# A change to a kernel

A Trainium2 kernel in raw Bass. Each change is traced through the code before it is run; then its result is given, and at the end why.

## The inputs

From the reference program:

~~~python
kernel_name = 'mk_xattn_ffn_d1_seqx_r4_cf50e4'
~~~

The reference program's inputs, by name, type and shape:

~~~text
x: float32 [2, 1024, 256]
ctx_1024: float32 [2, 77, 256]
mask_1xSxS2_ff0: float32 [1, 1024, 77]
L0_xattn_kernel_q: float32 [256, 256]
L0_xattn_bias_q: float32 [256]
L0_xattn_kernel_k: float32 [256, 256]
L0_xattn_bias_k: float32 [256]
L0_xattn_kernel_v: float32 [256, 256]
L0_xattn_bias_v: float32 [256]
L0_ffn_gate_w: float32 [256, 32]
L0_ffn_shared_gate_w: float32 [256, 512]
L0_ffn_shared_up_w: float32 [256, 512]
L0_ffn_shared_down_w: float32 [512, 256]
L0_ffn_routed_gate_w: float32 [32, 256, 512]
L0_ffn_routed_up_w: float32 [32, 256, 512]
L0_ffn_routed_down_w: float32 [32, 512, 256]
~~~

## The kernel

This version passes the check below. Parts that the changes do not touch are left out, as marked.

~~~python
from contextlib import ExitStack
import concourse.bass as bass
from concourse import mybir
ALU = mybir.AluOpType
ACT = mybir.ActivationFunctionType
AX = mybir.AxisListType
F32 = mybir.dt.float32
BF16 = mybir.dt.bfloat16
I32 = mybir.dt.int32
U32 = mybir.dt.uint32
P = 128
def build_cross_attention_moe(nc, x, ctx_in, mask, wq, bq, wk, bk, wv, bv, gate_w,
                              sh_gate_w, sh_up_w, sh_down_w, ex_gate_w, ex_up_w, ex_down_w, out):
    B, S, D = x.shape
    KV = ctx_in.shape[1]
    NE = gate_w.shape[1]
    FF = sh_gate_w.shape[1]
    T = B * S
    NT = T // P
    NTB = S // P
    NU = NT // 2
    KD = D // P
    KF = FF // P
    GT = 512
    NG = T // GT
# ... lines 26 to 48 stand in the diff
        def sem(name):
            return st.enter_context(nc.semaphore(name))
        bank = [st.enter_context(nc.psum_tensor(f"bank{i}", [P, 512], F32)) for i in range(8)]
        ident = sb("ident", [P, P])
        before = sb("before", [P, P], BF16)
        ones_bf = sb("ones_bf", [P, P], BF16)
# ... lines 55 to 64 stand in the diff
        def carve(parts, *shape):
            n = 1
            for s_ in shape:
                n *= s_
            a = taken[0]
            taken[0] += n
            assert taken[0] <= 2 * KF * GT
            view = h_place[0:parts, a:a + n]
            if len(shape) == 2:
                view = view.rearrange("p (a b) -> p a b", a=shape[0])
            return view
# ... lines 76 to 81 left out
        wqT = carve(P, KD, D)
        kT = carve(P, KD, B * KV)
        bq_wide = carve(P, KD, P)
        mask_sb = carve(P, NTB, KV)
        bq_row = sb("bq_row", [1, D])
        bk_row = sb("bk_row", [1, D])
        bv_row = sb("bv_row", [1, D])
        v_sb = sb("v_sb", [KV, B, D])
        qk = sb("qk", [P, KD, B * KV])
# ... lines 91 to 100 stand in the diff
        probs = sb("probs", [P, 6, KV])
# ... lines 102 to 105 left out
        mv2 = sb("mv2", [P, NT, 2])
# ... lines 107 to 109 left out
        shift1 = sb("shift1", [P, NT])
        rstd2 = sb("rstd2", [P, NT])
# ... lines 112 to 114 left out
        xnT = sb("xnT", [P, KD, T])
        gate_sb = sb("gate_sb", [P, KD, NE])
        top8 = sb("top8", [P, NT, 8])
        idx8 = sb("idx8", [P, NT, 8], U32)
        half_tanh = sb("half_tanh", [P, NT])
# ... lines 120 to 164 stand in the diff
        gate_in = sem("gate_in")
# ... lines 166 to 176 stand in the diff
        prep_pe = sem("prep_pe")
# ... lines 178 to 182 left out
        tA = sem("tA")
# ... lines 184 to 193 left out
        xn2_ready = sem("xn2_ready")
        tE = sem("tE")
# ... lines 196 to 198 left out
        tanh_ready = sem("tanh_ready")
# ... lines 200 to 216 stand in the diff
        h_ready = sem("h_ready")
        hT_done = sem("hT_done")
# ... lines 219 to 232 stand in the diff
            def load_expert(e, s):
                sp.dma_start(ring_gu[:, s, 0], ex_gate_w[bass.ds(e, 1)].rearrange("a (k p) f -> p (a k) f", p=P)).then_inc(gu_in[s], 16)
                sp.dma_start(ring_gu[:, s, 1], ex_up_w[bass.ds(e, 1)].rearrange("a (k p) f -> p (a k) f", p=P)).then_inc(gu_in[s], 16)
                sp.dma_start(ring_d[:, s], ex_down_w[bass.ds(e, 1)].rearrange("a (m p) d -> p (a m) d", p=P)).then_inc(d_in[s], 16)
            sp.dma_start(x1[:, 0:4], x_t[:, 0:4]).then_inc(x_in[0], 16)
            sp.dma_start(ctx_sb, ctx_in.rearrange("b k d -> k b d")).then_inc(ctx_w_in, 16)
            for dst, src in ((wk_sb, wk), (wq_sb, wq), (wv_sb, wv)):
                sp.dma_start(dst, src.rearrange("(k p) d -> p k d", p=P)).then_inc(ctx_w_in, 16)
            for dst, src in ((bq_row, bq), (bk_row, bk), (bv_row, bv)):
                sp.dma_start(dst[:], src.rearrange("(a d) -> a d", a=1)).then_inc(ctx_w_in, 16)
            sp.dma_start(mask_sb, mask[0].rearrange("(i p) k -> p i k", p=P)).then_inc(mask_in, 16)
            for g in range(1, 4):
                sp.dma_start(x1[:, 4 * g:4 * g + 4], x_t[:, 4 * g:4 * g + 4]).then_inc(x_in[g], 16)
            sp.dma_start(gate_sb[:], gate_w.rearrange("(k p) e -> p k e", p=P)).then_inc(gate_in, 16)
            sp.dma_start(shg[:], sh_gate_w.rearrange("(k p) f -> p k f", p=P)).then_inc(shared_in, 16)
            sp.dma_start(shu[:], sh_up_w.rearrange("(k p) f -> p k f", p=P)).then_inc(shared_in, 16)
# ... lines 249 to 268 stand in the diff
            def step(ins):
                steps[0] += 1
                ins.then_inc(pool_step, 1)
                pool.wait_ge(pool_step, steps[0])
            g_ = nc.gpsimd
            step(g_.memset(ident[:], 0.0))
            g_.affine_select(out=ident[:], in_=ident[:], compare_op=ALU.not_equal, fill=1.0, base=0,
                             pattern=[[-1, P]], channel_multiplier=1).then_inc(consts, 1)
            g_.memset(ones_row[:], 1.0).then_inc(consts, 1)
            step(g_.memset(power[:], -0.5))
            for g in range(4):
                a = 4 * g
                pool.wait_ge(ln1_stats, 4 * g + 4)
                step(g_.tensor_scalar(var1[:, a:a + 4], mv1[:, a:a + 4, 1], EPS, None, ALU.add))
                step(g_.tensor_tensor(rstd1[:, a:a + 4], var1[:, a:a + 4], power[:, 0:4], ALU.pow))
                step(g_.tensor_tensor(shift1[:, a:a + 4], mv1[:, a:a + 4, 0], rstd1[:, a:a + 4], ALU.mult))
                g_.tensor_scalar(shift1[:, a:a + 4], shift1[:, a:a + 4], -1.0, None, ALU.mult).then_inc(rstd1_ready, 1)
            g_.memset(ones_bf[:], 1.0).then_inc(consts, 1)
            step(g_.memset(before[:], 0.0))
            g_.affine_select(out=before[:], in_=before[:], compare_op=ALU.is_ge, fill=1.0, base=0,
# ... lines 289 to 299 stand in the diff
                a = 2 * u
                pool.wait_ge(ln2_stats, 2 * u + 2)
# ... lines 302 to 362 stand in the diff
            steps = [0]
            def step(ins):
                steps[0] += 1
                ins.then_inc(dve_step, 1)
                dve.wait_ge(dve_step, steps[0])
            def layer_stats(u, stats, mv, done):
                a = 2 * u
                steps[0] += 1
                v.bn_stats(stats[:, a], x1[:, a]).then_inc(dve_step, 1)
                step(v.bn_stats(stats[:, a + 1], x1[:, a + 1]))
                for i in (a, a + 1):
                    v.bn_aggr(mv[:, i], stats[:, i]).then_inc(done, 1)
            def stage_mask(u):
# ... lines 376 to 382 left out
                v.tensor_reduce(nmax[:, a:a + 2], probs[:, c:c + 2], AX.X, ALU.max, negate=True).then_inc(s_ready, 1)
            def stage_x1(u):
# ... lines 385 to 389 left out
                for j in (0, 1):
                    v.scalar_tensor_tensor(out=x1[:, a + j], in0=bank[3][:, j * D:(j + 1) * D],
                                           scalar=rsum[:, a + j:a + j + 1], in1=x1[:, a + j],
                                           op0=ALU.mult, op1=ALU.add).then_inc(x1_ready, 1)
# ... lines 394 to 406 stand in the diff
                dve.wait_ge(gate_ready, u + 1)
                for j in (0, 1):
                    g = bank[5][:, j * NE:(j + 1) * NE]
# ... lines 410 to 424 left out
            for b in range(B):
                v.tensor_tensor(mask_b[:, b], mask_sb,
                                bias_k[:, b * KV:(b + 1) * KV].rearrange("p (a k) -> p a k", a=1).to_broadcast([P, NTB, KV]),
                                ALU.add).then_inc(prep_dve, 1)
# ... lines 429 to 432 left out
            for t in range(2, NU + 6):
                if 0 <= t - 5 < NU:
                    stage_xn2(t - 5)
                if 0 <= t - 4 < NU:
                    stage_x1(t - 4)
                if 0 <= t - 6 < NU:
                    stage_top(t - 6)
# ... lines 440 to 446 stand in the diff
                            ALU.is_equal).then_inc(onehot_ready, 1)
            dve.wait_ge(onehot_ready, 1)
            dve.wait_ge(ranks_ready, 1)
            step(v.tensor_copy(tot, bank[7][:].rearrange("p (i e) -> p e i", e=NE)))
# ... lines 451 to 499 stand in the diff
                    dve.wait_ge(sh_silu, 2 * KF * it + n + 1)
                    v.tensor_tensor(h_s[:, g2, m], h_s[:, g2, m], bank[2 + n % 2][:], ALU.mult).then_inc(sh_h, 1)
                def shared_residual(w):
                    dve.wait_ge(sh_down, 4 * it + w + 1 + FREE_H)
                    rows = x1[:, bass.ds(2 * (4 * it + w), 2)]
                    v.tensor_tensor(rows, bank[4 + w % 2][:].rearrange(PARTS, t=2), rows, ALU.add).then_inc(residual_ready, 1)
# ... lines 506 to 511 left out
                shared_h(1, 2)
# ... lines 513 to 535 stand in the diff
            act.wait_ge(prep_pe, 2)
            a_.copy(wqT.rearrange("p k n -> p (k n)"), bank[7][:]).then_inc(prep_act, 1)
            act.wait_ge(prep_pe, 3)
# ... lines 539 to 549 stand in the diff
                if u >= 2:
                    act.wait_ge(logits_ready, u - 1)
                a_.copy(pairT[:, u % 2].rearrange("p j k c -> p (j k c)"), bank[0][:]).then_inc(pairT_ready, 1)
            def exponentials(u):
                act.wait_ge(s_ready, u + 1)
                for i in (2 * u, 2 * u + 1):
                    p_i = probs[:, 2 * (u % 3) + i % 2]
                    a_.activation(p_i, p_i, ACT.Exp, bias=nmax[:, i:i + 1],
                                  accum_out=psum_p[:, i:i + 1]).then_inc(p_ready, 1)
            def keep_probsT(u):
# ... lines 560 to 562 left out
                a_.copy(pT[:, u % 2].rearrange("p j c -> p (j c)"), bank[2][0:KV, 0:2 * P]).then_inc(pT_ready, 1)
            def keep_norm2T(u):
                act.wait_ge(tE, u + 1)
# ... lines 566 to 573 left out
            a_.copy(v_sb[:].rearrange("p k n -> p (k n)"), bank[3][0:KV, 0:B * D]).then_inc(prep_act, 1)
            act.wait_ge(prep_pe, 7)
            a_.mul(qk[:].rearrange("p k n -> p (k n)"), bank[2][:, 0:KD * B * KV], SCALE).then_inc(prep_act, 1)
            for t in range(1, NU + 8):
# ... lines 578 to 585 left out
                if 0 <= t - 3 < NU:
                    keep_probsT(t - 3)
                if 0 <= t - 7 < NU:
                    top_tanh(t - 7)
            with act.Fori(0, NG // 2) as it:
                for n in range(2 * KF):
                    act.wait_ge(sh_gu, 2 * KF * it + n + 1)
# ... lines 593 to 623 stand in the diff
            for s_, n in ((sh_h, FREE2), (sh_down, FREE_H), (y_ready, FREE1)):
                pe.sem_inc(s_, n)
            pe.wait_ge(consts, 2)
            pe.wait_ge(ctx_w_in, 16 * 7)
            for k in range(KD):
                for b in range(B):
                    c = (k * B + b) * KV
                    ins = te.transpose(bank[6][:, c:c + KV], ctx_sb[:, b, k * P:(k + 1) * P], ident[0:KV, 0:KV])
            ins.then_inc(prep_pe, 1)
            for dk in range(KD):
                for ik in range(KD):
                    ins = te.transpose(bank[7][:, dk * D + ik * P:dk * D + (ik + 1) * P],
                                       wq_sb[:, ik, dk * P:(dk + 1) * P], ident[:])
# ... lines 637 to 664 left out
            def transpose_pair(dst, src, a, done):
                for j in (0, 1):
                    for k in range(KD):
                        c = (j * KD + k) * P
                        ins = te.transpose(dst[:, c:c + P], src[:, a + j, k * P:(k + 1) * P], ident[:])
                ins.then_inc(done, 1)
            def norm_transposes(u):
# ... lines 672 to 678 stand in the diff
                    pe.wait_ge(s_ready, u)
                b = 2 * u // NTB
                for j in (0, 1):
                    for k in range(KD):
                        ins = te.matmul(bank[1][:, j * KV:(j + 1) * KV], pairT[:, u % 2, j, k],
# ... lines 684 to 692 left out
            def attend(u):
# ... lines 694 to 696 left out
                for j in (0, 1):
                    ins = te.matmul(bank[3][:, j * D:(j + 1) * D], pT[:, u % 2, j], v_sb[:, 2 * u // NTB],
                                    start=True, stop=True)
                ins.then_inc(av_ready, 1)
            def norm2_transposes(u):
# ... lines 702 to 708 stand in the diff
                    pe.wait_ge(top_ready, 2 * u)
                for j in (0, 1):
                    for k in range(KD):
                        ins = te.matmul(bank[5][:, j * NE:(j + 1) * NE], xnT[:, k, (2 * u + j) * P:(2 * u + j + 1) * P],
# ... lines 713 to 717 left out
            for t in range(1, NU + 6):
                if 0 <= t - 4 < NU:
                    attend(t - 4)
                if 0 <= t - 6 < NU:
                    gates(t - 6)
                if 0 <= t - 2 < NU:
                    logits(t - 2)
                if 0 <= t - 1 < NU:
                    norm_transposes(t - 1)
                if 0 <= t - 5 < NU:
                    norm2_transposes(t - 5)
# ... lines 729 to 744 stand in the diff
                    pe.wait_ge(sh_h, 2 * KF * it + n - 2 + 1 + FREE2)
                    tok = bass.ds((2 * it + g2) * GT, GT)
                    for w, b in ((shg, 0), (shu, 2)):
                        for k in range(KD):
                            ins = te.matmul(bank[b + n % 2][:], w[:, k, m * P:(m + 1) * P], xnT[:, k, tok],
                                            start=(k == 0), stop=(k == KD - 1))
                    ins.then_inc(sh_gu, 1)
                def shared_down(g2):
                    pe.wait_ge(sh_h, 2 * KF * it + KF * (g2 + 1) + FREE2)
                    for w in (2 * g2, 2 * g2 + 1):
                        if w >= 2:
                            pe.wait_ge(residual_ready, 4 * it + w - 1)
                        else:
                            pe.wait_ge(residual_ready, 4 * it)
                        for j in (0, 1):
                            c = (2 * (w - 2 * g2) + j) * P
                            for m in range(KF):
                                ins = te.matmul(bank[4 + w % 2][:, j * D:(j + 1) * D], h_s[:, g2, m, c:c + P],
# ... lines 763 to 768 left out
                shared_down(0)
# ... lines 770 to 789 stand in the diff
                        ins = te.matmul(bank[4][a * LW:(a + 1) * LW, 0:DH], hT[:, mp, mh * LW:(mh + 1) * LW],
                                        ring_d[:, s, m, a * DH:(a + 1) * DH],
# ... lines 792 to 813 stand in the diff
                    c0 = pe.value_load(chunk_first[0:1, bass.ds(e, 1)], min_val=0, max_val=MAX_CHUNKS - 1)
# ... lines 815 to 836 stand in the diff
        "L0_ffn_shared_gate_w", "L0_ffn_shared_up_w", "L0_ffn_shared_down_w",
        "L0_ffn_routed_gate_w", "L0_ffn_routed_up_w", "L0_ffn_routed_down_w"]
def kernel(**inputs):
# ... lines 840 to 849 left out
    shape = inputs["x"].shape
# ... lines 851 to 854 left out
~~~

## The check

Each version is built for the chip and then run in the instruction-level simulator with its race detector on. The run must end, and the outputs must be finite and agree with the reference within bounds. A version can fail by a data race, a semaphore race, a deadlock, NaN or inf, wrong values, a read of memory that it has not written, or a refusal by the build. The simulator fills memory that was never written with NaN and refuses most reads of bytes that still belong to an earlier tile.

## Change 1, to the kernel above

~~~diff
--- before.py
+++ after.py
@@ -26,23 +26,21 @@
     HALVES = 2
     LW = P // HALVES
     MAX_CHUNKS = NE + (T - NE) // LW
-    MAPS = MAX_CHUNKS + 1
+    MAX_PAIRS = (MAX_CHUNKS + 1) // 2
     FH, DH = FF // HALVES, D // HALVES
     RING = 8
-    NOWHERE = 2 * T
+    SORTED_RING = 4
     EPS = 1e-5
     SCALE = float(D) ** -0.5
     LOG_LW = LW.bit_length() - 1
     assert D == 256 and KD == 2 and GT == 4 * P and NE % RING == 0 and FF == 512
-    assert 2 * MAPS <= 512
+    assert 2 * MAX_PAIRS < P
     x_t = x.rearrange("b s d -> (b s) d").rearrange("(i p) d -> p i d", p=P)
-    out_rows = out.rearrange("b s d -> (b s) d")
-    scaled_rows = nc.dram_tensor("scaled_rows", [T, D], F32, kind="Internal").ap()
-    scaled_t = scaled_rows.rearrange("(i p) d -> p i d", p=P)
-    residual_rows = nc.dram_tensor("residual_rows", [T, D], F32, kind="Internal").ap()
-    residual_halves = residual_rows.rearrange("t (a d) -> (t a) d", a=HALVES)
-    out_halves = out_rows.rearrange("t (a d) -> (t a) d", a=HALVES)
-    residual_t = residual_rows.rearrange("(i p) d -> p i d", p=P)
+    out_t = out.rearrange("b s d -> (b s) d").rearrange("(i p) d -> p i d", p=P)
+    sorted_rows = nc.dram_tensor("sorted_rows", [T, D], F32, kind="Internal").ap()
+    sorted_t = sorted_rows.rearrange("(i p) d -> p i d", p=P)
+    slot_rows = nc.dram_tensor("slot_rows", [2 * MAX_PAIRS * LW, D], F32, kind="Internal").ap()
+    slot_c = slot_rows.rearrange("(c t) (a d) -> c a t d", t=LW, a=HALVES)
     with ExitStack() as st:
         def sb(name, shape, dt=F32):
             return st.enter_context(nc.sbuf_tensor(name, shape, dt))
@@ -55,10 +53,7 @@
         ones_row = sb("ones_row", [1, 2 * P])
         ones_scan = sb("ones_scan", [P, NE * NT])
         iota_row = sb("iota_row", [P, P])
-        iota_slot = sb("iota_slot", [P, P])
         iota_p = sb("iota_p", [P, 1])
-        half_p = sb("half_p", [P, 1])
-        tile_1 = sb("tile_1", [P, NT])
         power = sb("power", [P, NT])
         h_place = sb("h_place", [P, 2 * KF * GT])
         taken = [0]
@@ -91,10 +86,9 @@
         bias_k = sb("bias_k", [P, B * KV])
         mask_b = sb("mask_b", [P, B, NTB, KV])
         x1 = sb("x1", [P, NT, D])
-        xn1 = sb("xn1", [P, 4, D])
-        in_slot = xn1[:].rearrange("p a b -> p (a b)").bitcast(BF16).rearrange("p (i q) -> p i q", i=NT)
-        xn2 = sb("xn2", [P, 6, D])
-        xs = sb("xs", [P, 4, D])
+        xs_flat = sb("xs_flat", [P, KD * (T + LW)])
+        xn = xs_flat[:, 0:NT * D].rearrange("p (i d) -> p i d", i=NT)
+        xsT = xs_flat[:].rearrange("p (k t) -> p k t", k=KD)
         pairT = sb("pairT", [P, 2, 2, KD, P])
         tot_first = pairT[:].rearrange("p a b c d -> p (a b c d)").rearrange("p (w e i) -> p w e i", w=2, e=NE)
         tot, first = tot_first[:, 0], tot_first[:, 1]
@@ -120,45 +114,39 @@
         score = sb("score", [P, NT])
         expert_f = sb("expert_f", [P, NT])
         onehot = sb("onehot", [P, NT, NE], BF16)
-        mask_flat = mask_b[:].rearrange("p b i k -> p (b i k)")
-        place = mask_flat[:, 0:NT * NE].rearrange("p (i e) -> p i e", i=NT)
-        in_group = mask_flat[:, NT * NE:NT * (NE + MAPS // 2)].bitcast(BF16).rearrange("p (i c) -> p i c", i=NT)
+        place = mask_b[:].rearrange("p b i k -> p (b i k)")[:, 0:NT * NE].rearrange("p (i e) -> p i e", i=NT)
+        pos_f = sb("pos_f", [P, NT])
+        pos = sb("pos", [P, NT], I32)
         count_f = sb("count_f", [P, NE])
         chunk_i = sb("chunk_i", [P, NE], I32)
         chunk_f = sb("chunk_f", [P, NE])
         chunk_cum = sb("chunk_cum", [P, NE])
         adjust = sb("adjust", [P, NE])
+        padding = sb("padding", [P, NE])
         slot_f = sb("slot_f", [P, NT])
         slot_i = sb("slot_i", [P, NT], I32)
-        part_i = sb("part_i", [P, NT, 2], I32)
-        part_f = sb("part_f", [P, NT, 2])
-        marks = sb("marks", [P, NT, 2, MAPS], BF16)
-        slot_val = sb("slot_val", [P, MAPS])
-        pad = sb("pad", [P, MAPS])
-        row_f = sb("row_f", [P, MAPS])
-        half_f = sb("half_f", [P, MAPS])
-        gather_row = sb("gather_row", [P, MAPS], I32)
-        gather_half = sb("gather_half", [P, MAPS], I32)
-        scatter_half = sb("scatter_half", [P, MAPS], I32)
+        done_before = sb("done_before", [P, NE])
+        begin_f = sb("begin_f", [P, 1])
+        begin = sb("begin", [1, P], I32)
         chunk_n = sb("chunk_n", [1, NE], I32)
         chunk_first = sb("chunk_first", [1, NE], I32)
-        chunk_last = sb("chunk_last", [1, 1], I32)
+        pair_f = sb("pair_f", [1, 2])
+        pair_n = sb("pair_n", [1, 2], I32)
         chunk_end = sb("chunk_end", [1, NE], I32)
         shg = sb("shg", [P, KD, FF])
         shu = sb("shu", [P, KD, FF])
         shd = sb("shd", [P, KF, D])
         ring_gu = sb("ring_gu", [P, RING, 2, KD, FF])
         ring_d = sb("ring_d", [P, RING, KF, D])
-        xg = sb("xg", [LW, D])
         taken[0] = 0
-        xgT = carve(P, KD, LW)
+        x_c = carve(P, KD, LW)
         h_r = carve(P, FH)
         hT = carve(P, KF // HALVES, P)
-        res_g = carve(P, DH)
-        y_g = carve(P, DH)
-        x_numbers = sb("x_numbers", [LW, 1], I32)
-        res_numbers = sb("res_numbers", [P, 1], I32)
-        y_numbers = sb("y_numbers", [P, 1], I32)
+        y_c = carve(P, 2, DH)
+        y_t = xnT[:].rearrange("p k t -> p (k t)").rearrange("p (i d) -> p i d", i=NT)
+        sorted_own = sb("sorted_own", [P, 4, D])
+        sorted_pair = [sorted_own[:, 0:2], sorted_own[:, 2:4]] + [
+            pairT[:, b].rearrange("p j k c -> p (j k c)").rearrange("p (t d) -> p t d", t=2) for b in (0, 1)]
         x_in = [sem(f"x_in{g}") for g in range(4)]
         ctx_w_in = sem("ctx_w_in")
         mask_in = sem("mask_in")
@@ -166,11 +154,11 @@
         shared_in = sem("shared_in")
         gu_in = [sem(f"gu_in{s}") for s in range(RING)]
         d_in = [sem(f"d_in{s}") for s in range(RING)]
-        xs_out = [sem(f"xs_out{s}") for s in range(2)]
-        residual_out = sem("residual_out")
-        x_gathered = sem("x_gathered")
-        res_gathered = sem("res_gathered")
-        y_scattered = sem("y_scattered")
+        scattered = sem("scattered")
+        sorted_in = [sem(f"sorted_in{g}") for g in range(SORTED_RING)]
+        y_stored = [sem(f"y_stored{q}") for q in (0, 1)]
+        y_in = [sem(f"y_in{u}") for u in range(NU)]
+        out_done = sem("out_done")
         pool_step = sem("pool_step")
         dve_step = sem("dve_step")
         consts = sem("consts")
@@ -200,17 +188,18 @@
         xs_ready = sem("xs_ready")
         onehot_ready = sem("onehot_ready")
         ranks_ready = sem("ranks_ready")
-        marks_ready = sem("marks_ready")
-        map_done = sem("map_done")
-        rows_ready = sem("rows_ready")
+        pos_ready = sem("pos_ready")
+        slot_ready = sem("slot_ready")
+        begin_done = sem("begin_done")
+        tX = sem("tX")
+        xsT_ready = sem("xsT_ready")
         table_ready = sem("table_ready")
         sh_gu = sem("sh_gu")
         sh_silu = sem("sh_silu")
         sh_h = sem("sh_h")
         sh_down = sem("sh_down")
         residual_ready = sem("residual_ready")
-        xT_done = sem("xT_done")
-        xT_ready = sem("xT_ready")
+        x_ready = sem("x_ready")
         g_done = sem("g_done")
         u_done = sem("u_done")
         silu_done = sem("silu_done")
@@ -219,14 +208,13 @@
         hT_ready = sem("hT_ready")
         down_done = sem("down_done")
         y_ready = sem("y_ready")
-        numbers_ready = sem("numbers_ready")
-        pe_waited = sem("pe_waited")
+        sum_ready = sem("sum_ready")
         pool_waited = sem("pool_waited")
         PARTS = "p (t n) -> p t n"
         FLAT = "p a b -> p (a b)"
         FREE1, FREE2, FREE_H = 1, 2, 4
-        def chunk_count(eng):
-            return eng.value_load(chunk_end[0:1, NE - 1:NE], min_val=NE, max_val=MAX_CHUNKS)
+        def pair_count(eng):
+            return eng.value_load(pair_n[0:1, 0:1], min_val=NE // 2, max_val=MAX_PAIRS)
         block = st.enter_context(nc.Block())
         @block.sync
         def _(sp):
@@ -249,20 +237,24 @@
             sp.dma_start(shd[:], sh_down_w.rearrange("(m p) d -> p m d", p=P)).then_inc(shared_in, 16)
             for s in range(RING):
                 load_expert(s, s)
+            sp.wait_ge(scattered, 16 * NT)
+            sp.wait_ge(slot_ready, 2)
             for u in range(NU):
-                sp.wait_ge(xs_ready, 2 * u + 2)
-                b = 2 * (u % 2)
-                sp.dma_start(scaled_t[:, 2 * u:2 * u + 2], xs[:, b:b + 2]).then_inc(xs_out[u % 2], 16)
-            with sp.Fori(0, NU) as u:
-                sp.wait_ge(residual_ready, u + 1)
-                sp.dma_start(residual_t[:, bass.ds(2 * u, 2)], x1[:, bass.ds(2 * u, 2)]).then_inc(residual_out, 16)
-            sp.wait_ge(table_ready, 4)
+                b = u % SORTED_RING
+                if u >= SORTED_RING:
+                    sp.wait_ge(tX, u - SORTED_RING + 1)
+                sp.dma_start(sorted_pair[b], sorted_t[:, 2 * u:2 * u + 2]).then_inc(sorted_in[b], 16)
+            sp.wait_ge(table_ready, 3)
             with sp.Fori(0, NE // RING - 1) as it:
                 for s in range(RING):
                     e = RING * it + s
                     end = sp.value_load(chunk_end[0:1, bass.ds(e, 1)], min_val=1, max_val=MAX_CHUNKS)
                     sp.wait_ge(down_done, HALVES * end)
                     load_expert(e + RING, s)
+            for u in range(NU):
+                sp.wait_ge(sum_ready, u + 1)
+                sp.dma_start(out_t[:, 2 * u:2 * u + 2], x1[:, 2 * u:2 * u + 2]).then_inc(out_done, 16)
+            sp.wait_ge(out_done, 16 * NU)
         @block.gpsimd
         def _(pool):
             steps = [0]
@@ -289,11 +281,7 @@
                              pattern=[[-1, P]], channel_multiplier=1).then_inc(consts, 1)
             g_.iota(iota_row[:], pattern=[[1, P]], base=0, channel_multiplier=0,
                     allow_small_or_imprecise_dtypes=True).then_inc(consts, 1)
-            g_.iota(iota_slot[:], pattern=[[0, HALVES], [1, LW]], base=0, channel_multiplier=0,
-                    allow_small_or_imprecise_dtypes=True).then_inc(consts, 1)
             g_.iota(iota_p[:], pattern=[[0, 1]], base=0, channel_multiplier=1,
-                    allow_small_or_imprecise_dtypes=True).then_inc(consts, 1)
-            g_.iota(tile_1[:], pattern=[[1, NT]], base=1, channel_multiplier=0,
                     allow_small_or_imprecise_dtypes=True).then_inc(consts, 1)
             g_.memset(ones_scan[:], 1.0).then_inc(consts, 1)
             def rstd_2(u):
@@ -302,61 +290,34 @@
                 step(g_.tensor_scalar(var2[:, a:a + 2], mv2[:, a:a + 2, 1], EPS, None, ALU.add))
                 g_.tensor_tensor(rstd2[:, a:a + 2], var2[:, a:a + 2], power[:, 0:2], ALU.pow).then_inc(rstd2_ready, 1)
             def scaled(u):
-                a, b, c = 2 * u, 2 * (u % 2), 2 * (u % 3)
+                a = 2 * u
                 pool.wait_ge(tanh_ready, u + 1)
                 step(g_.tensor_scalar(score[:, a:a + 2], half_tanh[:, a:a + 2], 0.5, 0.5, ALU.mult, ALU.add))
-                pool.wait_ge(xn2_ready, 2 * u + 2)
-                if u >= 2:
-                    pool.wait_ge(xs_out[u % 2], 16 * (u // 2))
-                for i in (0, 1):
-                    g_.tensor_scalar(xs[:, b + i], xn2[:, c + i], score[:, a + i:a + i + 1], None,
-                                     ALU.mult).then_inc(xs_ready, 1)
+                pool.wait_ge(tE, u + 1)
+                for i in (a, a + 1):
+                    g_.tensor_scalar(xn[:, i], xn[:, i], score[:, i:i + 1], None, ALU.mult).then_inc(xs_ready, 1)
             for t in range(4, NU + 7):
                 if 0 <= t - 7 < NU:
                     scaled(t - 7)
                 if 0 <= t - 4 < NU:
                     rstd_2(t - 4)
-            def row_numbers(dst, table, g, n):
-                n_p = dst.shape[0]
-                g_.tensor_copy(dst[:], table[0:n_p, bass.ds(g, 1)]).then_inc(numbers_ready, 1)
-                pool.wait_ge(numbers_ready, n)
-                pool.sem_inc(pool_waited, 1)
-            def gather(dst, rows, numbers, table, g, n, done):
-                row_numbers(numbers, table, g, n)
+            pool.wait_ge(xs_ready, NT)
+            pool.wait_ge(pos_ready, 1)
+            for i in range(NT):
                 g_.indirect_dma_start(
-                    out=dst, out_offset=None, in_=rows,
-                    in_offset=bass.IndirectOffsetOnAxis(ap=numbers[:], axis=0)).then_inc(done, 16)
-            def gather_x(g, n):
-                gather(xg[:], scaled_rows, x_numbers, gather_row, g, n, x_gathered)
-            def gather_residual(g, n):
-                gather(res_g, residual_halves, res_numbers, gather_half, g, n, res_gathered)
-            def scatter(g, n):
-                row_numbers(y_numbers, scatter_half, g, n)
+                    out=sorted_rows, out_offset=bass.IndirectOffsetOnAxis(ap=pos[:, i:i + 1], axis=0),
+                    in_=xn[:, i, :], in_offset=None).then_inc(scattered, 16)
+            pool.wait_ge(scattered, 16 * NT)
+            g_.memset(xsT[:, :, T:T + LW], 0.0).then_inc(xsT_ready, 1)
+            pool.wait_ge(slot_ready, 1)
+            pairs = pair_count(pool)
+            for q in (0, 1):
+                pool.wait_ge(y_stored[q], 16 * pairs)
+            pool.sem_inc(pool_waited, 1)
+            for i in range(NT):
                 g_.indirect_dma_start(
-                    out=out_halves, out_offset=bass.IndirectOffsetOnAxis(ap=y_numbers[:], axis=0),
-                    in_=y_g, in_offset=None, bounds_check=HALVES * T - 1, oob_is_err=False).then_inc(y_scattered, 16)
-            pool.wait_ge(rows_ready, 3)
-            for s in range(2):
-                pool.wait_ge(xs_out[s], 16 * (NU // 2))
-            gather_x(0, 1)
-            pool.wait_ge(table_ready, 4)
-            ng = chunk_count(pool)
-            pool.wait_ge(xT_done, 1)
-            gather_x(1, 2)
-            pool.wait_ge(residual_out, 16 * NU)
-            gather_residual(0, 3)
-            with pool.Fori(1, ng) as g:
-                pool.wait_ge(xT_done, g + 1)
-                pool.sem_inc(pool_waited, 1)
-                gather_x(g + 1, 3 * g + 1)
-                pool.wait_ge(y_ready, g + FREE1)
-                pool.sem_inc(pool_waited, 1)
-                scatter(g - 1, 3 * g + 2)
-                gather_residual(g, 3 * g + 3)
-            pool.wait_ge(y_ready, ng + FREE1)
-            pool.sem_inc(pool_waited, 1)
-            scatter(pool.value_load(chunk_last[:], min_val=NE - 1, max_val=MAX_CHUNKS - 1), 3 * ng + 1)
-            pool.wait_ge(y_scattered, 16 * ng)
+                    out=y_t[:, i, :], out_offset=None, in_=slot_rows,
+                    in_offset=bass.IndirectOffsetOnAxis(ap=slot_i[:, i:i + 1], axis=0)).then_inc(y_in[i // 2], 16)
         @block.vector
         def _(dve):
             v = nc.vector
@@ -394,13 +355,11 @@
                 dve.wait_ge(x1_ready, 2 * u + 2)
                 layer_stats(u, stats2, mv2, ln2_stats)
             def stage_xn2(u):
-                a, c = 2 * u, 2 * (u % 3)
+                a = 2 * u
                 dve.wait_ge(rstd2_ready, u + 1)
-                if u >= 3:
-                    dve.wait_ge(xs_ready, 2 * (u - 3) + 2)
-                    dve.wait_ge(tE, u - 2)
-                for i in (0, 1):
-                    v.tensor_scalar(xn2[:, c + i], x1[:, a + i], mv2[:, a + i, 0:1], rstd2[:, a + i:a + i + 1],
+                dve.wait_ge(tA, u + 1)
+                for i in (a, a + 1):
+                    v.tensor_scalar(xn[:, i], x1[:, i], mv2[:, i, 0:1], rstd2[:, i:i + 1],
                                     ALU.subtract, ALU.mult).then_inc(xn2_ready, 1)
             def stage_top(u):
                 a = 2 * u
@@ -440,7 +399,7 @@
                 if 0 <= t - 2 < NU:
                     stage_mask(t - 2)
             dve.wait_ge(top_ready, NT)
-            dve.wait_ge(consts, 9)
+            dve.wait_ge(consts, 7)
             step(v.tensor_copy(expert_f[:], idx8[:, :, 0]))
             v.tensor_tensor(onehot[:], iota_row[:, 0:NE].rearrange("p (a e) -> p a e", a=1).to_broadcast([P, NT, NE]),
                             expert_f[:].rearrange("p (i a) -> p i a", a=1).to_broadcast([P, NT, NE]),
@@ -451,49 +410,42 @@
             step(v.tensor_tensor_scan(first.rearrange(FLAT), ones_scan[:], tot.rearrange(FLAT), 0.0,
                                       ALU.mult, ALU.add))
             step(v.tensor_tensor(first, first, tot, ALU.subtract))
+            step(v.tensor_tensor(place, bank[6][:].rearrange("p (i e) -> p i e", e=NE),
+                                 first.rearrange("p e i -> p i e"), ALU.add))
+            step(v.tensor_tensor(place, place, onehot[:], ALU.mult))
+            step(v.tensor_reduce(pos_f[:], place, AX.X, ALU.add))
+            v.tensor_copy(pos[:], pos_f[:]).then_inc(pos_ready, 1)
             step(v.tensor_reduce(count_f[:], tot, AX.X, ALU.add))
-            step(v.tensor_scalar(count_f[:], count_f[:], 1.0, LW - 1.0, ALU.max, ALU.add))
-            step(v.tensor_copy(chunk_i[:], count_f[:]))
+            step(v.tensor_scalar(chunk_f[:], count_f[:], 1.0, LW - 1.0, ALU.max, ALU.add))
+            step(v.tensor_copy(chunk_i[:], chunk_f[:]))
             step(v.tensor_scalar(chunk_i[:], chunk_i[:], LOG_LW, None, ALU.arith_shift_right))
             step(v.tensor_copy(chunk_f[:], chunk_i[:]))
-            step(v.tensor_tensor_scan(chunk_cum[:], ones_scan[:, 0:NE], chunk_f[:], 0.0, ALU.mult, ALU.add))
-            step(v.tensor_tensor(adjust[:], chunk_cum[:], chunk_f[:], ALU.subtract))
-            step(v.scalar_tensor_tensor(out=adjust[:], in0=adjust[:], scalar=float(LW), in1=first[:, :, 0],
+            steps[0] += 1
+            v.tensor_tensor_scan(chunk_cum[:], ones_scan[:, 0:NE], chunk_f[:], 0.0, ALU.mult, ALU.add).then_inc(dve_step, 1)
+            step(v.scalar_tensor_tensor(out=padding[:], in0=chunk_f[:], scalar=float(LW), in1=count_f[:],
                                         op0=ALU.mult, op1=ALU.subtract))
-            step(v.tensor_tensor(place, bank[6][:].rearrange("p (i e) -> p i e", e=NE),
-                                 first.rearrange("p e i -> p i e"), ALU.add))
-            step(v.tensor_tensor(place, place,
-                                 adjust[:].rearrange("p (a e) -> p a e", a=1).to_broadcast([P, NT, NE]), ALU.add))
-            step(v.tensor_tensor(place, place, onehot[:], ALU.mult))
+            step(v.tensor_tensor_scan(adjust[:], ones_scan[:, 0:NE], padding[:], 0.0, ALU.mult, ALU.add))
+            step(v.tensor_tensor(adjust[:], adjust[:], padding[:], ALU.subtract))
+            step(v.tensor_tensor(place, onehot[:],
+                                 adjust[:].rearrange("p (a e) -> p a e", a=1).to_broadcast([P, NT, NE]), ALU.mult))
             step(v.tensor_reduce(slot_f[:], place, AX.X, ALU.add))
-            step(v.tensor_copy(slot_i[:], slot_f[:]))
-            step(v.tensor_scalar(part_i[:, :, 0], slot_i[:], LOG_LW, None, ALU.arith_shift_right))
-            step(v.tensor_scalar(part_i[:, :, 1], slot_i[:], LW - 1, None, ALU.bitwise_and))
-            step(v.tensor_copy(part_f[:], part_i[:]))
-            v.tensor_tensor(in_slot, iota_slot[:].rearrange("p (a e) -> p a e", a=1).to_broadcast([P, NT, P]),
-                            part_f[:, :, 1:2].to_broadcast([P, NT, P]), ALU.is_equal).then_inc(marks_ready, 1)
-            step(v.tensor_tensor(in_group, iota_row[:, 0:MAPS].rearrange("p (a e) -> p a e", a=1).to_broadcast([P, NT, MAPS]),
-                                 part_f[:, :, 0:1].to_broadcast([P, NT, MAPS]), ALU.is_equal))
-            v.tensor_tensor(marks[:, :, 0], in_group, tile_1[:].rearrange("p (i a) -> p i a", a=1).to_broadcast([P, NT, MAPS]),
-                            ALU.mult).then_inc(marks_ready, 1)
-            v.tensor_scalar(marks[:, :, 1], in_group, iota_p[:], None, ALU.mult).then_inc(marks_ready, 1)
+            step(v.tensor_tensor(slot_f[:], slot_f[:], pos_f[:], ALU.add))
+            v.tensor_copy(slot_i[:], slot_f[:]).then_inc(slot_ready, 1)
+            step(v.tensor_scalar(done_before[:], chunk_cum[:], iota_p[:], None, ALU.is_le))
+            step(v.tensor_tensor(done_before[:], done_before[:], padding[:], ALU.mult))
+            step(v.tensor_reduce(begin_f[:], done_before[:], AX.X, ALU.add))
+            v.scalar_tensor_tensor(out=begin_f[:], in0=iota_p[:], scalar=float(LW), in1=begin_f[:],
+                                   op0=ALU.mult, op1=ALU.subtract).then_inc(slot_ready, 1)
+            step(v.tensor_scalar(pair_f[:, 0:1], chunk_cum[0:1, NE - 1:NE], 1.0, None, ALU.add))
+            step(v.tensor_copy(pair_n[:, 0:1], pair_f[:, 0:1]))
+            step(v.tensor_scalar(pair_n[:, 0:1], pair_n[:, 0:1], 1, None, ALU.arith_shift_right))
+            step(v.tensor_copy(pair_f[:, 0:1], pair_n[:, 0:1]))
+            step(v.scalar_tensor_tensor(out=pair_f[:, 1:2], in0=pair_f[:, 0:1], scalar=2.0, in1=chunk_cum[0:1, NE - 1:NE],
+                                        op0=ALU.mult, op1=ALU.subtract))
+            step(v.tensor_copy(pair_n[:, 1:2], pair_f[:, 1:2]))
             v.tensor_copy(chunk_n[:], chunk_f[0:1]).then_inc(table_ready, 1)
             v.tensor_copy(chunk_end[:], chunk_cum[0:1]).then_inc(table_ready, 1)
-            v.tensor_scalar(chunk_last[:], chunk_cum[0:1, NE - 1:NE], -1.0, None, ALU.add).then_inc(table_ready, 1)
             v.tensor_tensor(chunk_first[:], chunk_cum[0:1], chunk_f[0:1], ALU.subtract).then_inc(table_ready, 1)
-            dve.wait_ge(map_done, 1)
-            step(v.tensor_scalar(slot_val[:], bank[0][:, 0:MAPS], float(P), -float(P), ALU.mult, ALU.add))
-            step(v.tensor_tensor(slot_val[:], slot_val[:], bank[0][:, MAPS:2 * MAPS], ALU.add))
-            steps[0] += 1
-            v.tensor_scalar(row_f[:], slot_val[:], 0.0, None, ALU.max).then_inc(dve_step, 1)
-            steps[0] += 1
-            v.tensor_scalar(pad[:], slot_val[:], 0.0, float(HALVES * T), ALU.is_lt, ALU.mult).then_inc(dve_step, 1)
-            step(v.tensor_scalar(half_p[:], iota_p[:], float(LW), None, ALU.is_ge))
-            v.tensor_copy(gather_row[:], row_f[:]).then_inc(rows_ready, 1)
-            step(v.tensor_scalar(half_f[:], row_f[:], float(HALVES), half_p[:], ALU.mult, ALU.add))
-            v.tensor_copy(gather_half[:], half_f[:]).then_inc(rows_ready, 1)
-            step(v.tensor_tensor(pad[:], pad[:], half_f[:], ALU.add))
-            v.tensor_copy(scatter_half[:], pad[:]).then_inc(rows_ready, 1)
             with dve.Fori(0, NG // 2) as it:
                 def shared_h(g2, m):
                     n = KF * g2 + m
@@ -513,23 +465,42 @@
                 shared_h(1, 3)
                 shared_residual(2)
                 shared_residual(3)
-            def gated(g):
-                dve.wait_ge(silu_done, g + 1)
-                dve.wait_ge(u_done, HALVES * (g + 1))
+            dve.wait_ge(begin_done, 1)
+            step(v.tensor_scalar(begin[:], bank[0][0:1, 0:P], float(T), None, ALU.min))
+            def take_x(c):
+                col = dve.value_load(begin[0:1, bass.ds(c, 1)], min_val=0, max_val=T)
+                dve.wait_ge(u_done, HALVES * c)
+                v.tensor_copy(x_c, xsT[:, :, bass.ds(col, LW)]).then_inc(x_ready, 1)
+            def gated(c):
+                dve.wait_ge(silu_done, c + 1)
+                dve.wait_ge(u_done, HALVES * (c + 1))
                 v.tensor_tensor(h_r, h_r, bank[1][:, 0:FH], ALU.mult).then_inc(h_ready, 1)
-            def finish(g, scattered_before):
-                dve.wait_ge(down_done, HALVES * (g + 1))
-                dve.wait_ge(res_gathered, 16 * (g + 1))
-                if scattered_before:
-                    dve.wait_ge(y_scattered, 16 * g)
-                v.tensor_tensor(y_g, bank[4][:, 0:DH], res_g, ALU.add).then_inc(y_ready, 1)
-            dve.wait_ge(table_ready, 4)
-            ng = chunk_count(dve)
+            def take_y(c, q, n_stored):
+                dve.wait_ge(down_done, HALVES * (c + 1))
+                if n_stored is not None:
+                    dve.wait_ge(y_stored[q], 16 * n_stored)
+                v.tensor_copy(y_c[:, q], bank[4][:, 0:DH]).then_inc(y_ready, 1)
+            dve.wait_ge(xsT_ready, NU + 1)
+            pairs = pair_count(dve)
+            take_x(0)
             gated(0)
-            with dve.Fori(1, ng) as g:
-                gated(g)
-                finish(g - 1, True)
-            finish(dve.value_load(chunk_last[:], min_val=NE - 1, max_val=MAX_CHUNKS - 1), True)
+            take_x(1)
+            gated(1)
+            take_x(2)
+            take_y(0, 0, None)
+            with dve.Fori(1, pairs) as p:
+                gated(2 * p)
+                take_x(2 * p + 1)
+                take_y(2 * p - 1, 1, p - 1)
+                gated(2 * p + 1)
+                take_x(2 * p + 2)
+                take_y(2 * p, 0, p)
+            dve.wait_ge(down_done, HALVES * 2 * pairs)
+            dve.wait_ge(y_stored[0], 16 * pairs)
+            v.tensor_copy(y_c[:, 1], bank[4][:, 0:DH]).then_inc(y_ready, 1)
+            for u in range(NU):
+                dve.wait_ge(y_in[u], 32)
+                v.tensor_tensor(x1[:, 2 * u:2 * u + 2], x1[:, 2 * u:2 * u + 2], y_t[:, 2 * u:2 * u + 2], ALU.add).then_inc(sum_ready, 1)
         @block.scalar
         def _(act):
             a_ = nc.scalar
@@ -539,11 +510,9 @@
             a_.copy(bq_wide.rearrange("p k n -> p (k n)"), bank[4][:, 0:KD * P]).then_inc(prep_act, 1)
             def normalise(u):
                 act.wait_ge(rstd1_ready, u // 2 + 1)
-                if u >= 2:
-                    act.wait_ge(tA, u - 1)
                 for i in (0, 1):
                     n = 2 * u + i
-                    a_.activation(xn1[:, 2 * (u % 2) + i], x1[:, n], ACT.Identity, bias=shift1[:, n:n + 1],
+                    a_.activation(xn[:, n], x1[:, n], ACT.Identity, bias=shift1[:, n:n + 1],
                                   scale=rstd1[:, n:n + 1]).then_inc(xn_ready, 1)
             def keep_normT(u):
                 act.wait_ge(tA, u + 1)
@@ -593,31 +562,39 @@
                     if n % KF == 0:
                         act.wait_ge(sh_down, 4 * it + 2 * (n // KF) - 4 + 2 + FREE_H)
                     a_.activation(h_s[:, n // KF, n % KF], bank[n % 2][:], ACT.Silu).then_inc(sh_silu, 1)
-            def silu(g, waits):
-                act.wait_ge(g_done, HALVES * (g + 1))
-                if waits:
-                    act.wait_ge(hT_done, g)
+            act.wait_ge(xsT_ready, 1)
+            for u in range(NU):
+                act.wait_ge(tX, u + 1)
+                a_.copy(xsT[:, :, 2 * P * u:2 * P * (u + 1)].rearrange("p k (j c) -> p j k c", j=2),
+                        bank[6 + u % 2][:].rearrange("p (j k c) -> p j k c", j=2, k=KD)).then_inc(xsT_ready, 1)
+            def silu(c):
+                act.wait_ge(g_done, HALVES * (c + 1))
+                act.wait_ge(hT_done, c)
                 a_.activation(h_r, bank[0][:, 0:FH], ACT.Silu).then_inc(silu_done, 1)
-            def keep_xT(g, waits):
-                act.wait_ge(xT_done, g + 1)
-                if waits:
-                    act.wait_ge(u_done, HALVES * g)
-                a_.copy(xgT.rearrange(FLAT), bank[2][:, 0:KD * LW]).then_inc(xT_ready, 1)
-            def keep_hT(g, waits):
-                act.wait_ge(hT_done, g + 1)
-                if waits:
-                    act.wait_ge(down_done, HALVES * g)
+            def keep_hT(c):
+                act.wait_ge(hT_done, c + 1)
+                act.wait_ge(down_done, HALVES * c)
                 a_.copy(hT.rearrange(FLAT), bank[3][:, 0:FH]).then_inc(hT_ready, 1)
-            act.wait_ge(table_ready, 4)
-            ng = chunk_count(act)
-            keep_xT(0, False)
-            silu(0, False)
-            keep_xT(1, True)
-            keep_hT(0, False)
-            with act.Fori(1, ng) as g:
-                silu(g, True)
-                keep_xT(g + 1, True)
-                keep_hT(g, True)
+            def store_y(c, q):
+                act.wait_ge(y_ready, c + 1 + FREE1)
+                act.dma_start(slot_c[bass.ds(c, 1)].rearrange("c a t d -> (c a) t d"), y_c[:, q]).then_inc(y_stored[q], 16)
+            act.wait_ge(table_ready, 3)
+            pairs = pair_count(act)
+            silu(0)
+            keep_hT(0)
+            silu(1)
+            keep_hT(1)
+            store_y(0, 0)
+            with act.Fori(1, pairs) as p:
+                silu(2 * p)
+                keep_hT(2 * p)
+                store_y(2 * p - 1, 1)
+                silu(2 * p + 1)
+                keep_hT(2 * p + 1)
+                store_y(2 * p, 0)
+            last = pairs * 2 - 1
+            act.wait_ge(y_ready, 2 * pairs + FREE1)
+            act.dma_start(slot_c[bass.ds(last, 1)].rearrange("c a t d -> (c a) t d"), y_c[:, 1]).then_inc(y_stored[1], 16)
         @block.tensor
         def _(pe):
             te = nc.tensor
@@ -672,7 +649,7 @@
                 pe.wait_ge(xn_ready, 2 * u + 2)
                 if u:
                     pe.wait_ge(pairT_ready, u)
-                transpose_pair(bank[0], xn1, 2 * (u % 2), tA)
+                transpose_pair(bank[0], xn, 2 * u, tA)
             def logits(u):
                 pe.wait_ge(pairT_ready, u + 1)
                 if u:
@@ -702,7 +679,7 @@
                 pe.wait_ge(xn2_ready, 2 * u + 2)
                 if u:
                     pe.wait_ge(xnT_ready, u)
-                transpose_pair(bank[4], xn2, 2 * (u % 3), tE)
+                transpose_pair(bank[4], xn, 2 * u, tE)
             def gates(u):
                 pe.wait_ge(xnT_ready, u + 1)
                 if u:
@@ -729,16 +706,10 @@
                 if 0 <= t - 3 < NU:
                     probs_transposes(t - 3)
             pe.wait_ge(onehot_ready, 1)
-            pe.wait_ge(consts, 9)
+            pe.wait_ge(consts, 7)
             te.matmul(bank[6][:], before[:], onehot[:].rearrange("p i e -> p (i e)"), start=True, stop=True)
             te.matmul(bank[7][:], ones_bf[:], onehot[:].rearrange("p i e -> p (i e)"), start=True, stop=True).then_inc(ranks_ready, 1)
-            pe.wait_ge(marks_ready, 3)
-            for i in range(NT):
-                ins = te.matmul(bank[0][:, 0:2 * MAPS], in_slot[:, i], marks[:, i].rearrange(FLAT),
-                                start=(i == 0), stop=(i == NT - 1))
-            ins.then_inc(map_done, 1)
             pe.wait_ge(shared_in, 48)
-            pe.wait_ge(rows_ready, 1)
             with pe.Fori(0, NG // 2) as it:
                 def shared_up(g2, m):
                     n = KF * g2 + m
@@ -770,20 +741,29 @@
                 shared_up(1, 2)
                 shared_up(1, 3)
                 shared_down(1)
+            pe.wait_ge(residual_ready, NU)
+            pe.wait_ge(slot_ready, 2)
+            te.matmul(bank[0][0:1, 0:P], begin_f[:], ident[:], start=True, stop=True).then_inc(begin_done, 1)
+            for u in range(NU):
+                b = u % SORTED_RING
+                pe.wait_ge(sorted_in[b], 16 * (u // SORTED_RING + 1))
+                if u >= 2:
+                    pe.wait_ge(xsT_ready, u)
+                transpose_pair(bank[6 + u % 2], sorted_pair[b], 0, tX)
             def gate_up(c, s):
-                pe.wait_ge(xT_ready, c + 1)
+                pe.wait_ge(x_ready, c + 1)
                 pe.wait_ge(h_ready, c)
                 for w, done in ((0, g_done), (1, u_done)):
                     for k in range(KD):
                         for a in range(HALVES):
-                            ins = te.matmul(bank[w][a * LW:(a + 1) * LW, 0:FH], xgT[:, k],
+                            ins = te.matmul(bank[w][a * LW:(a + 1) * LW, 0:FH], x_c[:, k],
                                             ring_gu[:, s, w, k, a * FH:(a + 1) * FH],
                                             start=(k == 0), stop=(k == KD - 1))
                             if k == KD - 1:
                                 ins.then_inc(done, 1)
-            def down(c, s):
-                pe.wait_ge(hT_ready, c + 1)
-                pe.wait_ge(y_ready, c + FREE1)
+            def down_of(n, s):
+                pe.wait_ge(hT_ready, n)
+                pe.wait_ge(y_ready, n)
                 for m in range(KF):
                     mh, mp = m // (KF // HALVES), m % (KF // HALVES)
                     for a in range(HALVES):
@@ -792,22 +772,13 @@
                                         start=(m == 0), stop=(m == KF - 1))
                         if m == KF - 1:
                             ins.then_inc(down_done, 1)
-            def x_transposes(c):
-                pe.wait_ge(x_gathered, 16 * (c + 1))
-                pe.wait_ge(xT_ready, c)
-                pe.sem_inc(pe_waited, 1)
-                for k in range(KD):
-                    ins = te.transpose(bank[2][:, k * LW:(k + 1) * LW], xg[:, k * P:(k + 1) * P], ident[0:LW, 0:LW])
-                ins.then_inc(xT_done, 1)
             def h_transposes(c):
                 pe.wait_ge(h_ready, c + 1)
                 pe.wait_ge(hT_ready, c)
                 for m in range(KF // HALVES):
                     ins = te.transpose(bank[3][:, m * P:(m + 1) * P], h_r[:, m * P:(m + 1) * P], ident[:])
                 ins.then_inc(hT_done, 1)
-            pe.wait_ge(residual_ready, NU)
-            pe.wait_ge(table_ready, 4)
-            x_transposes(0)
+            pe.wait_ge(table_ready, 3)
             with pe.Fori(0, NE // RING) as it:
                 for s in range(RING):
                     e = RING * it + s
@@ -815,22 +786,27 @@
                     n = pe.value_load(chunk_n[0:1, bass.ds(e, 1)], min_val=1, max_val=MAX_CHUNKS - NE + 1)
                     pe.wait_ge(gu_in[s], 32 * it + 32)
                     gate_up(c0, s)
-                    x_transposes(c0 + 1)
                     if s:
-                        down(c0 - 1, s - 1)
+                        down_of(c0, s - 1)
                     else:
                         with pe.If(it > 0):
-                            down(c0 - 1, RING - 1)
+                            down_of(c0, RING - 1)
                     h_transposes(c0)
                     pe.wait_ge(d_in[s], 16 * it + 16)
                     with pe.If(n > 1):
                         with pe.Fori(1, n) as j:
                             gate_up(c0 + j, s)
-                            x_transposes(c0 + j + 1)
-                            down(c0 + j - 1, s)
+                            down_of(c0 + j, s)
                             h_transposes(c0 + j)
                         pe.nop()
-            down(pe.value_load(chunk_last[:], min_val=NE - 1, max_val=MAX_CHUNKS - 1), RING - 1)
+            pairs = pair_count(pe)
+            odd = pe.value_load(pair_n[0:1, 1:2], min_val=0, max_val=1)
+            with pe.If(odd > 0):
+                end = pe.value_load(chunk_end[0:1, NE - 1:NE], min_val=NE, max_val=MAX_CHUNKS)
+                gate_up(end, RING - 1)
+                down_of(end, RING - 1)
+                h_transposes(end)
+            down_of(2 * pairs, RING - 1)
     return nc
 _INS = ["x", "ctx_1024", "mask_1xSxS2_ff0", "L0_xattn_kernel_q", "L0_xattn_bias_q", "L0_xattn_kernel_k",
         "L0_xattn_bias_k", "L0_xattn_kernel_v", "L0_xattn_bias_v", "L0_ffn_gate_w",
~~~

### Trace

1. Hunks in order.
 - Constants: MAPS becomes MAX_PAIRS, and SORTED_RING appears. DRAM sorted_rows and slot_rows replace the old row tensors.
 - SBUF: xs_flat (xn and xsT are views of it) replaces xn1, xn2 and xs. New are pos_f, pos, padding, done_before, begin_f, begin, pair_f, pair_n and sorted_own. The carve now holds x_c, h_r, hT and y_c. y_t aliases xnT, and sorted_pair[2..3] alias pairT.
 - Semaphores: scattered, sorted_in, y_stored, y_in, out_done, pos_ready, slot_ready, begin_done, tX, xsT_ready, x_ready and sum_ready.
 - SP: sorted loads, expert reloads, output stores.
 - Pool: scatter of xn, memset of the xsT tail, final gather from slot_rows.
 - DVE: xn2 into xn, positions, slots, begin, pair_n, then the chunk loop by pairs and the final sum.
 - ACT: normalise, xsT copies, silu, keep_hT, store_y.
 - PE: begin matmul in bank 0, sorted transposes in banks 6 and 7, down_of, an odd dummy chunk.

2. Sizes. x_in has four groups of four tiles, so NT=16, T=2048, NU=8. Bank 6 of 512 columns viewed with NE gives NE=32. MAX_CHUNKS = 32+2016//64 = 63 and MAX_PAIRS = 32. The assertion 64 < 128 holds. xs_flat takes 16,896 B and sorted_own 4,096 B. Removed xn1, xn2 and xs take 14,336 B and marks about 4 KiB, so growth is small. The carve needs 128+256+256+256 floats of 4,096.

3. consts. Two iotas that incremented it are gone. What remains is ident, ones_row, ones_bf, before, iota_row, iota_p and ones_scan: seven, matching `wait_ge(consts, 7)`.

4. Does the xn/xsT overlap lose data? xn spans floats 0..4095, and the xsT tail for k=0 (2048..2111) lies inside it. Pool does the memset after `wait_ge(scattered, 16 * NT)`, when every scatter source has been read. ACT's first xsT copy follows `wait_ge(xsT_ready, 1)`, which only the memset can meet. stage_xn2 rewrites xn[:, i] after tA, and scaled rewrites it after tE. These overwrites are ordered.

5. Sorted loads. SP waits for all scatters and for slot_ready 2. The pairT alias held tot and first, whose last reads (count_f and place) are stepped before slot_ready. For u=4 the load waits tX≥1. PE at u=2 waits xsT_ready 2, meaning the memset and copy 0, so bank 6 is free.

6. Arithmetic. pos = first+rank, and slot = pos plus padding of earlier experts, which is 64·chunk_first+rank. begin[c] = 64c minus padding of experts with chunk_cum ≤ c. At c=C it gives 2048, clamped to T, and the slice ends at T+64, inside xsT. An empty expert gets one chunk and padding 64, which is consistent. Rows of the next expert in a short chunk land in slots that slot_i never names.

7. Chunk protocol. down_of(n) waits hT_ready n and y_ready n. y_ready starts at FREE1=1, so n means n-1 take_y's, and bank 4 is free. First trips: gate_up(0), h_transposes(0), gate_up(1), down_of(1), h_transposes(1). DVE runs take_x(0), gated(0), take_x(1), gated(1), take_x(2) needing u_done 4, then take_y(0). ACT's store_y(0) needs y_ready 2, which take_y(0) supplies. No cycle appears. The last take_x has c=2·pairs ≤ 64, and begin has 128 entries. An odd C adds the dummy chunk, so 2·pairs chunks run.

8. y_c reuse. take_y(2p-1, 1, p-1) waits for the p-1 earlier q=1 stores, and take_y(2p, 0, p) for the p earlier q=0 stores. The final copy into `y_c[:, 1]` follows `dve.wait_ge(y_stored[0], 16 * pairs)`. The previous reader of that slot is the store of chunk 2·pairs-3, counted on y_stored[1] and needing 16·(pairs-1). The wait instead names the q=0 stores. Does q=0 completion cover it? Both stores are on ACT's queue, q=1 issued earlier. The Trainium skill's DMA page says completion is not FIFO per issuing engine, though on one engine and queue a completed later descriptor means the earlier one has finished reading. The two transfers have the same shape, so the silicon hazard may be covered, but no semaphore names the store that reads y_c[:, 1]. A detector working by semaphores would report a write against a DMA read.

9. Who writes pair_n before each reader? DVE writes it in stepped instructions after both slot_ready increments (slot_i first, begin_f second) and before the table_ready increments. ACT and PE wait table_ready 3, and DVE has its own steps. Pool runs `pool.wait_ge(slot_ready, 1)` then `pairs = pair_count(pool)`, which loads pair_n[0:1, 0:1].

10. Can another Pool wait carry that order? Its nearest earlier waits are xs_ready, pos_ready and scattered. pos_ready is raised well before pair_n, and scattered is raised by Pool's own DMAs. The y_stored waits that would imply the table come after the load, since they use its result. The removed code had `pool.wait_ge(table_ready, 4)` ahead of its chunk_count, and that wait has gone. So Pool's load and DVE's three writes of pair_n are unordered. Sixteen scatters probably make the value final in time, so the schedule would likely hide it, yet no order exists.

11. Remaining places. y_t aliases xnT, whose readers end with the shared loop, and both y_stored waits precede the gathers. y_in[u] gets two DMAs and the wait is for the full 32. begin is stepped before value_load, and bank 0 is read before take_x(0) permits gate_up. store_y pairs a [2, 64, 128] DRAM view with a [128, 128] SBUF view. The element counts agree; the Trainium skill does not say whether a builder wants equal shapes.

12. Weighing. Step 9 is an unordered read against writes with no semaphore between them on any schedule. Step 8 is a second access whose wait names the other buffer's semaphore. Numbers would probably come out right, so the race detector is the expected reporter. The forecast is a data race, first on pair_n or on y_c[:, 1]. The main doubt is whether the detector covers register loads and how it treats two DMAs on one queue.

Verdict before the run: it fails with a data race (chance of passing: 17 in 100).

### Result

The version failed with a data race.

~~~text
RaceCondition: Single-core race (core 0)
READ(pair_n) without proper synchronization with prior op WRITE(pair_n) which is DVE instruction #186, but this READ is only synchronized with DVE instructions through #179.
Prior Instruction I-938 : DVE TensorScalarPtr wait:S[dve_step]>=89 out=[dt.int32@pair_n_set:[[2, 1], [1, 1]]] in=[dt.int32@pair_n_set:[[2, 1], [1, 1]], 1] op0=AluOpType.arith_shift_right reverse0=False op1=AluOpType.bypass reverse1=False apply_transpose=False is_tensor_scalar_addr=False is_scalar_tensor_tensor=False is_tensor_tensor_scan=False negate_second_output=False  update:S[dve_step]++1
Current Instruction I-532 :  PL TensorLoad wait:S[slot_ready]>=1 out=[R[Pool_tmp_load_pair_n_531]] in=[dt.int32@pair_n_set:[[2, 1], [1, 1]]] 
~~~

## Trying a fix

Steps 9 and 10 found it. Pool's TensorLoad I-532 of `pair_n` waits only `S[slot_ready]>=1`, which covers DVE through #179. The prior write, I-938, is DVE #186, the `arith_shift_right` in place on `pair_n[:, 0:1]`. The patch also mends step 8's wait on the wrong store semaphore.

~~~diff
--- before.py
+++ after.py
@@ -311,4 +311,5 @@
             g_.memset(xsT[:, :, T:T + LW], 0.0).then_inc(xsT_ready, 1)
             pool.wait_ge(slot_ready, 1)
+            pool.wait_ge(table_ready, 3)
             pairs = pair_count(pool)
             for q in (0, 1):
@@ -497,5 +498,5 @@
                 take_y(2 * p, 0, p)
             dve.wait_ge(down_done, HALVES * 2 * pairs)
-            dve.wait_ge(y_stored[0], 16 * pairs)
+            dve.wait_ge(y_stored[1], 16 * (pairs - 1))
             v.tensor_copy(y_c[:, 1], bank[4][:, 0:DH]).then_inc(y_ready, 1)
             for u in range(NU):
~~~

All three `table_ready` increments follow the stepped writes of `pair_n`, so Pool's load is ordered. DVE raises them without needing Pool's later work, so no cycle forms. The last write of `y_c[:, 1]` now waits for exactly the pairs-1 earlier stores from it; the final store is issued only after that write, so its increment is safe. The main risk is a later fault in the chunk loop, which the early stop may have hidden. Chance of passing: 77 in 100.

The patched version ran through, but was refused by a rule of the check.

~~~text
negative_wait: it waits on a semaphore against a negative constant, or a register that may be negative, for which a chip waits for ever: leave such a wait out: ['DVE_tmp_1193']
~~~

### A second try, on top of the first

The first fault is gone: the version runs through, and the `pair_n` race is no longer reported. The patch itself fell short. The message names one register, `DVE_tmp_1193`, as a wait target that may be negative. The likely source is the added `dve.wait_ge(y_stored[1], 16 * (pairs - 1))`. From `min_val=NE // 2` its least value is 16*(16-1) = 240, so it is not negative in fact, but the check evidently does not carry that bound through. The only other printed DVE wait with a possible subtraction in its count is 16*(p - 1) of `take_y(2 * p - 1, 1, p - 1)`, which starts at 0. A repair can order both kinds of reuse of `y_c[:, 1]` without subtracting. Waiting for 16*p at the end of trip p does so: the last trip has p = pairs-1.

~~~diff
--- before.py
+++ after.py
@@ -493,10 +493,10 @@
                 gated(2 * p)
                 take_x(2 * p + 1)
-                take_y(2 * p - 1, 1, p - 1)
+                take_y(2 * p - 1, 1, None)
                 gated(2 * p + 1)
                 take_x(2 * p + 2)
                 take_y(2 * p, 0, p)
+                dve.wait_ge(y_stored[1], 16 * p)
             dve.wait_ge(down_done, HALVES * 2 * pairs)
-            dve.wait_ge(y_stored[1], 16 * (pairs - 1))
             v.tensor_copy(y_c[:, 1], bank[4][:, 0:DH]).then_inc(y_ready, 1)
             for u in range(NU):
~~~

Each wait on `y_stored` in DVE now has a positive count, and trip p ends only after all p stores from `y_c[:, 1]`, which covers the next trip and the final copy. No cycle forms: the store of chunk 2p-1 needs `y_ready` from `take_y(2 * p - 1)` and the transposes of chunk 2p, all fed earlier in the trip. The rest of the run already went through. What remains is that the register may come from another wait. Chance of passing: 88 in 100.

The patched version passed the check.

The pass confirms the Pool wait; the patched version was not run on a chip. The later hunks add more order than needed: DVE ends every trip waiting for an odd chunk's store. Both subtractions went together, so neither is proven the refused one. Neither count can be negative, since `pairs` is at least 16 and `p` starts at 1, so for the refusal the second try only quiets the check. "The only other printed DVE wait" is false: `down_done` takes `c = 2 * p - 1`. "Wrong store semaphore" overstates: equal-shaped stores share rings, so the original wait on `y_stored[0]` already ordered the final copy, and that part of the patch was not needed.

## Why change 1 failed

The deciding rule is in the Trainium skill's architecture page: engines run independently and order each other only through semaphores. Before the change, `pool.wait_ge(table_ready, 4)` gave Pool that order.

On a chip. The gap is the same: a stale count would set the `y_stored` waits wrongly, and the final gathers could start before the stores land.

The refusal's rule: a chip waits for ever on a negative count, so none may be possible.

The trace in hindsight. The forecast was right. Steps 9 and 10 decided it: they name the reader, the writer, the too-early wait and the one that was lost.

Step 8 is not borne out where it says "A detector working by semaphores would report a write against a DMA read". The message names only `pair_n`, and both tries replaced the original `dve.wait_ge(y_stored[0], 16 * pairs)`. Within one ring a later packet's write comes after an earlier packet's read. Equal-shaped stores on ACT's queue use the same rings, so a full count for the last q=0 store covers the reads of the store of chunk 2·pairs-3. The wait names the other buffer's semaphore and still carries the order. The patched version's wait on `y_stored[1]`, at the end of each trip, only comes earlier than the next trip's `take_y` needs it.

Step 10's "Sixteen scatters probably make the value final in time" is a guess. The result settles the first half of step 12's doubt: register loads are checked. It does not say how two DMAs on one queue are treated.

To carry over. When a rewrite moves an engine's register load to a new table, find the last instruction that writes the loaded element and check that a wait before the load, directly or through other waits, can be met only after that write is complete. An increment by an earlier instruction of the writing engine does not give that order.
